# A change to a kernel

A Trainium2 kernel in raw Bass. Each change is traced through the code before it is run; then its result is given, and at the end why.

## The inputs

From the reference program:

~~~python
kernel_name = 'mk_flamingo_gated_d1_seqx_r2_7133c5'
~~~

The reference program's inputs, by name, type and shape:

~~~text
x: float32 [16, 256, 512]
ctx_1024: float32 [16, 256, 512]
g_xattn: float32 [1]
g_ffn: float32 [1]
L0_xattn_igate_kernel: float32 [1536, 8]
L0_xattn_igate_bias: float32 [8]
L0_xattn_fgate_kernel: float32 [1536, 8]
L0_xattn_fgate_bias: float32 [8]
L0_ffn_w_gate: float32 [2048, 512]
L0_ffn_w_up: float32 [2048, 512]
L0_ffn_w_down: float32 [512, 2048]
~~~

## The kernel

This version passes the check below. Parts that the changes do not touch are left out, as marked.

~~~python
from contextlib import ExitStack
import concourse.bass as bass
from concourse import mybir
F32 = mybir.dt.float32
F16 = mybir.dt.float16
BF16 = mybir.dt.bfloat16
ALU = mybir.AluOpType
ACT = mybir.ActivationFunctionType
AX_X = mybir.AxisListType.X
P = 128
MAGIC32 = 12582912.0
MAGIC16 = 1536.0
# ... lines 13 to 17 left out
STAT_K, RSTD_K, Q_K = 4, 2, 2
# ... lines 19 to 29 stand in the diff
    CH = 512
    NC = FF // CH
# ... lines 32 to 34 left out
    assert T == 2 and KD == 4 and NC == 4 and NH == 8 and KF == 16 and B % 2 == 0
    with ExitStack() as stack:
        def sb(name, shape, dt):
            return stack.enter_context(nc.sbuf_tensor(name, shape, dt))
        def psum(name, shape, dt):
            return stack.enter_context(nc.psum_tensor(name, shape, dt))
        def sem(name):
# ... lines 42 to 62 stand in the diff
        wprod = sb("wprod", [P, 3], F32)
# ... lines 64 to 67 left out
        mv = sb("mv", [P, T, 2], F32)
        lnv = sb("lnv", [P, T], F32)
        rstd = sb("rstd", [P, T], F32)
        q = sb("q", [P, T, D], F32)
        qT = [sb(f"qT{i}", [P, KD, S], F32) for i in range(2)]
        cT = [sb(f"cT{i}", [P, KD, S], F32) for i in range(2)]
# ... lines 74 to 98 left out
        x2 = [sb(f"x2_{i}", [P, T, D], F32) for i in range(2)]
# ... lines 100 to 111 left out
        xm = ysq
# ... lines 113 to 119 stand in the diff
        hmax = sb("hmax", [P, T], F32)
        hm1 = sb("hm1", [P, T], F32)
# ... lines 122 to 128 stand in the diff
        tp = psum("tp", [P, 512], F32)
# ... lines 130 to 144 stand in the diff
        gp_passed, dve_passed, pe_passed = sem("gp_passed"), sem("dve_passed"), sem("pe_passed")
        stat_step = sem("stat_step")
        rstd_step = sem("rstd_step")
# ... lines 148 to 166 left out
        g_full = sem("g_full")
        u_full = sem("u_full")
        g_free = sem("g_free")
        r2_ready = sem("r2_ready")
        h_done = sem("h_done")
# ... lines 172 to 175 left out
        def at(n, *batches):
            return isinstance(n, int) and n in batches
# ... lines 178 to 190 left out
        def token_use(n):
            return 10 if at(n, 0) else ITER * LAST + 7 if at(n, LAST) else ITER * n + 9
# ... lines 193 to 198 left out
        def alone(eng, passed):
# ... lines 200 to 207 stand in the diff
            step(None, 0, 1, 1)
# ... lines 209 to 213 left out
            step(LAST - 1, LAST, None, 0)
# ... lines 215 to 237 stand in the diff
                        sp.wait_ge(x2_ready[t], n - 1)
                sp.dma_start(xs[par][:, :, :], x[bass.ds(n, 1), :, :].rearrange("o (t p) d -> p (o t) d", p=P)).then_inc(x_in[par], 16)
                sp.dma_start(cx[par][:, :, :], ctx_in[bass.ds(n, 1), :, :].rearrange("o (t p) d -> p (o t) d", p=P)).then_inc(c_in[par], 16)
# ... lines 241 to 250 stand in the diff
                        store(b - 1, 1)
                    store(b, 0)
                if m is not None and n is not None and not at(m, LAST):
                    load(m + 1, 1 - par)
            schedule(sp, step)
            store(LAST, 1)
            for t in range(T):
                sp.wait_ge(out_done[t], 16 * B)
        @block.gpsimd
        def _(gp):
            nc.gpsimd.memset(ident[:, :], 0.0).then_inc(consts, 1)
            gp.wait_ge(consts, 1)
            nc.gpsimd.affine_select(out=ident[:, :], in_=ident[:, :], compare_op=ALU.not_equal, fill=1.0,
                                    base=0, pattern=[[-1, P]], channel_multiplier=1).then_inc(consts, 1)
            nc.gpsimd.memset(eps_ln[:, :], LN_EPS).then_inc(consts, 1)
            nc.gpsimd.memset(upper[:, :], 1.0).then_inc(consts, 1)
            nc.gpsimd.memset(ones[:, :], 1.0).then_inc(consts, 1)
            nc.gpsimd.memset(zeros8[:, :], 0.0).then_inc(consts, 1)
            for i in range(2):
# ... lines 270 to 300 stand in the diff
                        dv = dmat[:, 2 * p + e, 0:3:2, :]
                        nc.gpsimd.affine_select(out=dv, in_=dv, compare_op=ALU.is_ge, fill=0.0, base=0,
                                                pattern=[[0, 2], [1, P]], channel_multiplier=-1).then_inc(d_ready, 1)
                    if p == 1:
                        gp.wait_ge(c_in[npar], loads_of(n, npar))
                        if not at(n, 0):
                            gp.wait_ge(tp_full, head_use(n - 1, NP - 1) + 1)
# ... lines 308 to 345 stand in the diff
                if not (isinstance(k, int) and k < 2):
                    act.wait_ge(h_done, k - 1)
                nc.scalar.activation(relu[:, c % 2, :], gb[c % 2][:, :], ACT.Relu).then_inc(g_free, 1)
                act.wait_ge(g_free, k + 1)
                nc.scalar.activation(relu[:, c % 2, :], relu[:, c % 2, :], ACT.Square).then_inc(r2_ready, 1)
            def columns(m, i, dst, t):
                act.wait_ge(a_full[t], column_use(m, i) + 1)
                nc.scalar.activation(dst[:, :, t * P:(t + 1) * P],
                                     ab[t][:, :].rearrange("p (k s) -> p k s", s=P), ACT.Copy).then_inc(a_free[t], 1)
            def hidden_cols(b, t):
                act.wait_ge(a_full[0], hidden_use(b, t) + 1)
                if not (at(b, 0) and t == 0):
                    act.wait_ge(y_full, 2 * b + t)
                nc.scalar.activation(hqT[:, 0:KF // 2, :], abh[0].rearrange("p (k s) -> p k s", s=P), ACT.Copy,
                                     bias=-MAGIC16).then_inc(a_free[0], 1)
            def tokens(n, npar):
                for t in range(T):
                    act.wait_ge(a_full[t], token_use(n) + 1)
                    nc.scalar.activation(xqT[npar][:, t, :, :], abh[t][:, 0:D].rearrange("p (k s) -> p k s", s=P), ACT.Copy,
                                         bias=-MAGIC16).then_inc(a_free[t], 1)
# ... lines 366 to 368 left out
            def exponentials(n, p, npar):
                act.wait_ge(a_full[p % 2], exponent_use(n, p // 2) + 1)
                for e in range(2):
# ... lines 372 to 374 left out
                    last = nc.scalar.activation(dmat[:, hd, 2, :], eb[:, P:S], ACT.Exp, bias=a[npar][:, 1, hd:hd + 1])
                last.then_inc(a_free[p % 2], 1)
            def heads(n, p):
# ... lines 378 to 380 left out
                nc.scalar.activation(ysb[:, :, 2 * p:2 * p + 2, :],
                                     tp[:, 0:T * 2 * VW].rearrange("p (t e v) -> p t e v", t=T, e=2),
                                     ACT.Copy).then_inc(tp_free, 1)
            def rstd_of(variances, logs, out_tile, step_sem, base):
                nc.scalar.activation(logs, variances, ACT.Ln, bias=eps_ln[:, :]).then_inc(step_sem, 1)
                act.wait_ge(step_sem, base + 1)
                nc.scalar.activation(out_tile, logs, ACT.Exp, scale=-0.5).then_inc(step_sem, 1)
            def step(b, n, m, par):
                npar = 1 - par
                prev = b is not None and not at(b, 0)
# ... lines 391 to 440 stand in the diff
                if n is not None:
                    heads(n, 3)
                    act.wait_ge(tp_free, head_use(n, NP - 1) + 1)
# ... lines 444 to 456 stand in the diff
                    act.wait_ge(rms_step, 2 * n + 1)
# ... lines 458 to 472 stand in the diff
                    act.wait_ge(ln2_step, LN2_K * n + 12)
                    nc.scalar.activation(xq[:, 1, :], xm[:, 1, :], ACT.Copy, scale=qs[:, 1:2], bias=MAGIC16).then_inc(xq_ready, 1)
                if m is not None:
                    act.wait_ge(gate_step, GATE_K * m + 1)
                    nc.scalar.activation(eabs[:, :, :], nabs[:, :, :], ACT.Exp).then_inc(gate_act, 1)
                    act.wait_ge(gate_act, 2 * m + 1)
# ... lines 479 to 496 stand in the diff
        def _(dve):
            def weight_scale(m):
                base = WINV[m] - 3
                dve.wait_ge(total_done, m + 1)
                nc.vector.tensor_reduce(wmean[:, m:m + 1], yb[:, 0:4], axis=AX_X, op=ALU.add).then_inc(winv_step, 1)
                dve.wait_ge(winv_step, base + 1)
                nc.vector.tensor_scalar(wmean[:, m:m + 1], wmean[:, m:m + 1], 1.0 / (FF * D), QUANT_EPS,
                                        ALU.mult, ALU.max).then_inc(winv_step, 1)
                dve.wait_ge(winv_step, base + 2)
# ... lines 506 to 532 stand in the diff
                dve.wait_ge(u_full, k + 1)
                nc.vector.tensor_tensor(h[t][:, c * CH:(c + 1) * CH], relu[:, c % 2, :], ub[c % 2][:, :],
                                        ALU.mult).then_inc(h_done, 1)
            def hidden_max(b, t, part):
                split = (3, 2)[t]
                first, last = ((0, split), (split, NC))[part]
                dve.wait_ge(h_done, 8 * b + 4 * t + last)
                nc.vector.tensor_reduce(hmaxes[:, t, part:part + 1], h[t][:, first * CH:last * CH], axis=AX_X, op=ALU.max,
                                        apply_absolute_value=True).then_inc(quant_step, 1)
            def quantise_hidden(b, t, par):
# ... lines 543 to 547 left out
                nc.vector.tensor_scalar(hm1[:, t:t + 1], hmax[:, t:t + 1], c3[par][:, t:t + 1], QUANT_EPS,
                                        ALU.mult, ALU.max).then_inc(quant_step, 1)
# ... lines 550 to 552 left out
                nc.vector.tensor_scalar(hqs[:, t:t + 1], rhm[:, t:t + 1], c3[par][:, t:t + 1], 127.0,
# ... lines 554 to 560 stand in the diff
                    nc.vector.tensor_scalar(hq[:, half], h[t][:, half], hqs[:, t:t + 1], MAGIC16, ALU.mult, ALU.add).then_inc(quant_step, 1)
                nc.vector.tensor_scalar(dq[:, t:t + 1], hm1[:, t:t + 1], wprod[:, 2:3], None, ALU.mult).then_inc(quant_step, 1)
            def hidden_cols(b, t):
                dve.wait_ge(a_full[1], hidden_use(b, t) + 1)
                if not (at(b, 0) and t == 0):
                    dve.wait_ge(y_full, 2 * b + t)
                nc.vector.tensor_scalar(hqT[:, KF // 2:KF, :], abh[1].rearrange("p (k s) -> p k s", s=P), MAGIC16, None,
                                        ALU.subtract).then_inc(a_free[1], 1)
# ... lines 569 to 576 left out
            def attention_stats(m, par):
                dve.wait_ge(x_in[par], loads_of(m, par))
                for t in range(T):
                    nc.vector.bn_stats(st[:, t, :], xs[par][:, t, :]).then_inc(stat_step, 1)
                for t in range(T):
                    dve.wait_ge(stat_step, STAT_K * m + 1 + t)
                    alone(dve, dve_passed)
                    nc.vector.bn_aggr(mv[:, t, :], st[:, t, :]).then_inc(stat_step, 1)
            def attention_norm(m, par):
                dve.wait_ge(rstd_step, RSTD_K * (m + 1))
                dve.wait_ge(stat_step, STAT_K * (m + 1))
                for t in range(T):
                    nc.vector.tensor_scalar(q[:, t, :], xs[par][:, t, :], mv[:, t, 0:1], rstd[:, t:t + 1],
                                            ALU.subtract, ALU.mult).then_inc(q_ready, 1)
# ... lines 591 to 624 left out
            def weigh(n, hd):
                dve.wait_ge(a_full[hd % 2], score_use(n, hd // 2) + 1)
                dve.wait_ge(d_ready, NH * n + hd + 1)
                dh = dmat[:, hd, :, :].rearrange("p c s -> p (c s)")
                nc.vector.scalar_tensor_tensor(dh, ab[hd % 2][:, 0:3 * P], HD ** -0.5, dh,
                                               ALU.mult, ALU.mult).then_inc(a_free[hd % 2], 1)
# ... lines 631 to 651 left out
            def scale_heads(n):
                dve.wait_ge(rms_step, 2 * n + 2)
                nc.vector.scalar_tensor_tensor(scl[:, :, :], rz[:, :, :], tanhs[:, 0:1], rn[:, :, :],
                                               ALU.mult, ALU.mult).then_inc(post_step, 1)
                dve.wait_ge(post_step, POST_K * n + 9)
                for t in range(T):
                    nc.vector.tensor_tensor(yo[:, t, :].rearrange("p (h d) -> p h d", d=HD), ysb[:, t, :, 0:HD],
                                            scl[:, t, :, None].to_broadcast([P, NH, HD]), ALU.mult).then_inc(post_step, 1)
            def residual(n, npar):
                dve.wait_ge(post_step, POST_K * n + 10)
                if not at(n, 0, 1):
                    dve.wait_ge(o_ready, 2 * n - 2)
                nc.vector.tensor_tensor(x2[npar][:, 0, :], yo[:, 0, :], xs[npar][:, 0, :], ALU.add).then_inc(x2_ready[0], 1)
# ... lines 665 to 698 left out
            def step(b, n, m, par):
                npar = 1 - par
                prev = b is not None and not at(b, 0)
                first = n is None and m is not None
                second = b is None and n is not None
                if b is not None:
                    hidden(b, 0, 0)
                    hidden(b, 0, 1)
                    if prev:
# ... lines 708 to 780 stand in the diff
                    quantise_tokens(n, npar)
                if m is not None:
# ... lines 783 to 794 stand in the diff
                    cumulative(m, par)
                if b is not None:
                    hidden(b, 1, 3)
# ... lines 798 to 811 stand in the diff
                        output(b, 0, par)
            schedule(dve, step)
            hidden_cols(LAST, 1)
            output(LAST, 1, LAST % 2)
# ... lines 816 to 848 stand in the diff
                        last = nc.tensor.matmul(bank[c % 2][:, :], xqT[par][:, t, d, :], w[:, d, c * CH:(c + 1) * CH],
                                                start=(d == 0), stop=(d == KD - 1))
                    last.then_inc(full, 1)
            def hidden_transposes(b, t):
                use = hidden_use(b, t)
                for e in range(2):
                    pe.wait_ge(quant_step, QUANT_K * (2 * b + t) + QUANT_K - 2 + e)
                    pe.wait_ge(a_free[e], use)
                    for s in range(KF // 2):
                        piece = e * KF // 2 + s
                        last = nc.tensor.transpose(abh[e][:, s * P:(s + 1) * P], hq[:, piece * P:(piece + 1) * P], identh[:, :])
                    last.then_inc(a_full[e], 1)
            def down(b, t, first, last, between=None):
                for c in range(first, last):
                    if c == 0 and not (at(b, 0) and t == 0):
# ... lines 864 to 869 stand in the diff
                    if between is not None:
                        between(c - first)
            def scores(n, hd, npar):
                e, kd = hd % 2, hd // 2
                rows = slice(HD * e, HD * (e + 1))
                pe.wait_ge(a_free[e], score_use(n, kd))
                nc.tensor.matmul(ab[e][:, 0:S], cT[npar][rows, kd, 0:P], qT[npar][rows, kd, 0:S], start=True, stop=True)
                nc.tensor.matmul(ab[e][:, S:S + P], cT[npar][rows, kd, P:S], qT[npar][rows, kd, P:S], start=True, stop=True).then_inc(a_full[e], 1)
            def heads_out(n, p, npar):
                pe.wait_ge(values_ready, n + 1)
                pe.wait_ge(tp_free, head_use(n, p))
                for e in range(2):
# ... lines 882 to 887 left out
                    last = nc.tensor.matmul(o1, dmat[:, hd, 2, :], values[:, 1, hd, :], start=False, stop=True)
# ... lines 889 to 941 left out
            def token_columns(n):
                for t in range(T):
# ... lines 944 to 948 left out
                    for kd in range(KD):
                        last = nc.tensor.transpose(abh[t][:, kd * P:(kd + 1) * P], xq[:, t, kd * P:(kd + 1) * P], identh[:, :])
                    last.then_inc(a_full[t], 1)
            def step(b, n, m, par):
                npar = 1 - par
                prev = b is not None and not at(b, 0)
                first = n is None and m is not None
                second = b is None and n is not None
                third = at(b, 0)
                if b is not None and not third:
                    chunk(b, 0, 0, par)
                if n is not None:
                    pe.wait_ge(max_step, MAX_K * (n + 1))
                    pe.wait_ge(mid_ready, n + 1)
# ... lines 963 to 970 stand in the diff
                if b is not None:
# ... lines 972 to 980 left out
                if n is not None and not third:
                    exponents(n, 2, npar)
# ... lines 983 to 1010 stand in the diff
                    scores(n, 7, npar)
# ... lines 1012 to 1023 stand in the diff
                    hidden_transposes(b, 0)
# ... lines 1025 to 1029 left out
                if b is not None:
                    down(b, 0, 0, KF // 4)
                    down(b, 0, KF // 4, KF // 2, None if m is None else lambda i: gate_products(m, par, i, i + 1))
                elif m is not None:
                    gate_products(m, par, 0, KD)
                if m is not None:
                    q_columns(m, par)
# ... lines 1037 to 1045 stand in the diff
                if m is not None:
# ... lines 1047 to 1049 left out
                if m is not None:
# ... lines 1051 to 1073 stand in the diff
    gated_block(nc, *args, out)
    r = run_bass_kernel_spmd(nc, [arrays], core_ids=[0])
    return r.results[0]["out_0"]
~~~

## The check

Each version is built for the chip and then run in the instruction-level simulator with its race detector on. The run must end, and the outputs must be finite and agree with the reference within bounds. A version can fail by a data race, a semaphore race, a deadlock, NaN or inf, wrong values, a read of memory that it has not written, or a refusal by the build. The simulator fills memory that was never written with NaN and refuses most reads of bytes that still belong to an earlier tile.

## Change 1, to the kernel above

~~~diff
--- before.py
+++ after.py
@@ -19,11 +19,11 @@
 GATE_K, MAX_K, POST_K, LN2_K = 3, 4, 11, 16
 QUANT_K = 9
 GATES, CUMSUM, A_ROWS, MAX_COLS = 0, 1, 2, 3
-def gated_block(nc, x, ctx_in, g_xattn, g_ffn, wi, bi, wf, bf, w_gate, w_up, w_down, out):
+def gated_block(nc, x, ctx_in, small_in, w_gate, w_up, w_down, out):
     B, S, D = x.shape
-    NH = wi.shape[1]
+    NH = 8
     HD = D // NH
-    FF = w_gate.shape[0]
+    FF = w_gate.shape[1]
     T = S // P
     KD = D // P
     KF = FF // P
@@ -42,21 +42,21 @@
             return stack.enter_context(nc.semaphore(name))
         ident = sb("ident", [P, P], F32)
         identh = sb("identh", [P, P], F16)
-        identb = sb("identb", [P, P], BF16)
         upper = sb("upper", [P, P], F32)
         ones = sb("ones", [P, P], F32)
         zeros8 = sb("zeros8", [NH, S], F32)
         pick = sb("pick", [72, NH, P], BF16)
         eps_ln = sb("eps_ln", [P, 1], F32)
         eps_rms = sb("eps_rms", [P, 1], F32)
-        gk = sb("gk", [P, 3 * KD, 2 * NH], F32)
-        gbias = sb("gbias", [P, T, 2 * NH], F32)
-        tanhs = sb("tanhs", [P, 2], F32)
+        small = sb("small", [P, small_in.shape[1]], F32)
+        gk = small[:, 0:3 * KD * 2 * NH].rearrange("p (c g) -> p c g", g=2 * NH)
+        gbias = small[:, 3 * KD * 2 * NH:(3 * KD + T) * 2 * NH].rearrange("p (t g) -> p t g", t=T)
+        tanhs = small[:, (3 * KD + T) * 2 * NH:(3 * KD + T) * 2 * NH + 2]
+        minus_magic = sb("minus_magic", [P, 1], F32)
         wgT = sb("wgT", [P, KD, FF], BF16)
         wuT = sb("wuT", [P, KD, FF], BF16)
         wdT = sb("wdT", [P, KF, D], BF16)
         stage = [sb(f"stage{i}", [P, FF * D // P], F32) for i in range(2)]
-        rounded = sb("rounded", [P, 2, FF], BF16)
         asum = sb("asum", [P, 3, 4], F32)
         wmean = sb("wmean", [P, 3], F32)
         winv = sb("winv", [P, 3], F32)
@@ -113,7 +113,7 @@
         xq = sb("xq", [P, T, D], F16)
         xqT = [sb(f"xqT{i}", [P, T, KD, P], BF16) for i in range(2)]
         h = [stage[1][:, FF * t:FF * (t + 1)] for t in range(T)]
-        relu = stage[1][:, FF * 2:FF * 2 + 2 * CH].rearrange("p (i c) -> p i c", i=2)
+        relu = sb("relu", [P, 2, CH], F32)
         ot = [stage[1][:, FF * 2 + 2 * CH + D * t:FF * 2 + 2 * CH + D * (t + 1)] for t in range(T)]
         hqT = stage[1][:, FF * 3:FF * 3 + FF // 2].bitcast(BF16).rearrange("p (k s) -> p k s", s=P)
         hmaxes = sb("hmaxes", [P, T, 2], F32)
@@ -122,7 +122,7 @@
         rhm = sb("rhm", [P, T], F32)
         hqs = sb("hqs", [P, T], F32)
         dq = sb("dq", [P, T], F32)
-        hq = stage[0][:, 0:FF // 2].bitcast(F16)
+        hq = sb("hq", [P, FF], F16)
         gb = [psum(f"gb{i}", [P, CH], F32) for i in range(2)]
         ub = [psum(f"ub{i}", [P, CH], F32) for i in range(2)]
         yb = psum("yb", [P, D], F32)
@@ -130,15 +130,14 @@
         ab = [psum(f"ab{i}", [P, 512], F32) for i in range(2)]
         abh = [ab[i][:, :].bitcast(F16) for i in range(2)]
         w_in = [[sem(f"w_in{m}_{i}") for i in range(4)] for m in range(3)]
-        small_in = sem("small_in")
+        small_ready = sem("small_ready")
         consts = sem("consts")
         asum_done = [sem(f"asum_done{i}") for i in range(2)]
         total_done = sem("total_done")
         winv_step = sem("winv_step")
-        w_scaled = [sem(f"w_scaled{i}") for i in range(2)]
-        w_round = [sem(f"w_round{i}") for i in range(2)]
-        wt_full = sem("wt_full")
-        wt_free = sem("wt_free")
+        w_scaled = [sem(f"w_scaled{m}") for m in range(3)]
+        w_low = sem("w_low")
+        w_ready = [sem(f"w_ready{m}") for m in range(3)]
         tanh_done = sem("tanh_done")
         x_in = [sem(f"x_in{i}") for i in range(2)]
         c_in = [sem(f"c_in{i}") for i in range(2)]
@@ -200,8 +199,14 @@
             eng.sem_inc(passed, 1)
         PW = FF * D // P // 4
         WINV, WSUM = (3, 6, 11), (1, 4, 9)
-        def wt_bank(g):
-            return (gb + ub)[g % 4][:, :].bitcast(BF16)
+        def weight_piece(m, i):
+            return stage[m % 2][:, PW * i:PW * (i + 1)]
+        def ternary_piece(m, i):
+            if m == 2:
+                return wdT[:, KD * i:KD * (i + 1), :]
+            return (wgT, wuT)[m][:, :, CH * i:CH * (i + 1)]
+        def by_rows(piece):
+            return piece.rearrange("p (k c) -> p k c", k=KD)
         block = stack.enter_context(nc.Block())
         def schedule(eng, step):
             step(None, None, 0, 0)
@@ -215,23 +220,18 @@
             step(LAST, None, None, 1)
         @block.sync
         def _(sp):
+            sp.dma_start(small[:, :], small_in).then_inc(small_ready, 16)
             sp.dma_start(xs[0][:, :, :], x[0].rearrange("(t p) d -> p t d", p=P)).then_inc(x_in[0], 16)
             sp.dma_start(cx[0][:, :, :], ctx_in[0].rearrange("(t p) d -> p t d", p=P)).then_inc(c_in[0], 16)
-            for i, (kern, bias) in enumerate(((wi, bi), (wf, bf))):
-                sp.dma_start(gk[:, :, i * NH:(i + 1) * NH], kern.rearrange("(c p) h -> p c h", p=P)).then_inc(small_in, 16)
-                for t in range(T):
-                    sp.dma_start(gbias[:, t, i * NH:(i + 1) * NH],
-                                 bias.rearrange("(o h) -> o h", o=1).to_broadcast([P, NH])).then_inc(small_in, 16)
-            for i, g in enumerate((g_xattn, g_ffn)):
-                sp.dma_start(tanhs[:, i:i + 1], g.rearrange("(o h) -> o h", o=1).to_broadcast([P, 1])).then_inc(small_in, 16)
-            def weights(m, w):
-                wv = w.rearrange("(r p) d -> p r d", p=P)
-                sv = stage[m % 2][:, :].rearrange("p (r d) -> p r d", d=w.shape[1])
-                rows = w.shape[0] // P // 4
-                for i in range(4):
+            def weights(m, w, first, last):
+                wv = w.rearrange("(k p) f -> p k f", p=P)
+                for i in range(first, last):
                     if m == 2:
-                        sp.wait_ge(w_round[i % 2], i // 2 + 1)
-                    sp.dma_start(sv[:, rows * i:rows * (i + 1), :], wv[:, rows * i:rows * (i + 1), :]).then_inc(w_in[m][i], 16)
+                        sp.wait_ge(w_ready[0], i + 1)
+                        src = wv[:, KD * i:KD * (i + 1), :]
+                    else:
+                        src = wv[:, :, CH * i:CH * (i + 1)]
+                    sp.dma_start(by_rows(weight_piece(m, i)), src).then_inc(w_in[m][i], 16)
             def load(n, par):
                 if not (isinstance(n, int) and n < 2):
                     for t in range(T):
@@ -241,10 +241,11 @@
             def store(b, t):
                 sp.wait_ge(o_ready, 2 * b + t + 1)
                 sp.dma_start(out[bass.ds(b, 1), t * P:(t + 1) * P, :].rearrange("o p d -> p (o d)"), ot[t][:, :]).then_inc(out_done[t], 16)
-            weights(0, w_gate)
+            weights(0, w_gate, 0, 4)
+            weights(1, w_up, 0, 2)
             load(1, 1)
-            weights(1, w_up)
-            weights(2, w_down)
+            weights(1, w_up, 2, 4)
+            weights(2, w_down, 0, 4)
             def step(b, n, m, par):
                 if b is not None:
                     if not at(b, 0):
@@ -270,31 +271,27 @@
                 nc.gpsimd.memset(mparts[i][:, :], 0.0).then_inc(consts, 1)
             nc.gpsimd.memset(pick[:, :, :], 0.0).then_inc(consts, 1)
             nc.gpsimd.memset(eps_rms[:, :], RMS_EPS).then_inc(consts, 1)
+            nc.gpsimd.memset(minus_magic[:, :], -MAGIC32).then_inc(consts, 1)
             nc.gpsimd.memset(values[:, :, :, HD:VW], 1.0).then_inc(consts, 1)
-            gp.wait_ge(consts, 11)
+            gp.wait_ge(consts, 12)
             nc.gpsimd.affine_select(out=upper[:, :], in_=upper[:, :], compare_op=ALU.is_ge, fill=0.0,
                                     base=0, pattern=[[1, P]], channel_multiplier=-1).then_inc(consts, 1)
             for part in range(3):
-                gp.wait_ge(consts, 12 + part)
+                gp.wait_ge(consts, 13 + part)
                 nc.gpsimd.affine_select(out=pick[:, :, :], in_=pick[:, :, :], compare_op=ALU.not_equal, fill=1.0,
                                         base=-32 * part, pattern=[[-1, NH], [0, P]], channel_multiplier=1).then_inc(consts, 1)
             nc.gpsimd.tensor_copy(identh[:, :], ident[:, :]).then_inc(consts, 1)
-            nc.gpsimd.tensor_copy(identb[:, :], ident[:, :]).then_inc(consts, 1)
-            gp.wait_ge(small_in, 16 * 8)
+            gp.wait_ge(small_ready, 16)
             nc.gpsimd.tensor_tensor(gk[:, KD:2 * KD, :], gk[:, KD:2 * KD, :], gk[:, 2 * KD:3 * KD, :], ALU.add).then_inc(consts, 1)
             def scale_weight(m, i):
                 gp.wait_ge(winv_step, WINV[m])
-                w = stage[m % 2][:, PW * i:PW * (i + 1)]
-                nc.gpsimd.tensor_scalar(w, w, winv[:, m:m + 1], MAGIC32, ALU.mult, ALU.add).then_inc(w_scaled[0], 1)
+                w = weight_piece(m, i)
+                nc.gpsimd.tensor_scalar(w, w, winv[:, m:m + 1], MAGIC32, ALU.mult, ALU.add).then_inc(w_scaled[m], 1)
             def step(b, n, m, par):
                 if n is None:
-                    if m is not None:
-                        scale_weight(0, 0)
                     return
                 npar = 1 - par
                 for p in range(NP):
-                    if b is None and p == 2:
-                        scale_weight(0, 2)
                     gp.wait_ge(a_free[p % 2], exponent_use(n, p // 2) + 1)
                     alone(gp, gp_passed)
                     for e in range(2):
@@ -308,38 +305,40 @@
                         alone(gp, gp_passed)
                         nc.gpsimd.tensor_copy(values[:, :, :, 0:HD],
                                               cx[npar][:, :, :].rearrange("p t (h d) -> p t h d", d=HD)).then_inc(values_ready, 1)
+                    if b is None:
+                        scale_weight(0, p)
+                if at(b, 0):
+                    scale_weight(2, 0)
+                    scale_weight(2, 1)
                 if b is None:
                     scale_weight(1, 0)
-                    scale_weight(1, 2)
+                    scale_weight(1, 1)
                 gp.wait_ge(post_step, POST_K * n + 11)
                 if not at(n, 0, 1):
                     gp.wait_ge(o_ready, 2 * n - 2)
                 nc.gpsimd.tensor_tensor(x2[npar][:, 1, :], yo[:, 1, :], xs[npar][:, 1, :], ALU.add).then_inc(x2_ready[1], 1)
                 if b is None:
-                    scale_weight(2, 0)
-                    scale_weight(2, 2)
+                    scale_weight(1, 2)
+                    scale_weight(1, 3)
             schedule(gp, step)
         @block.scalar
         def _(act):
-            act.wait_ge(small_in, 16 * 8)
+            act.wait_ge(small_ready, 16)
             nc.scalar.activation(tanhs[:, :], tanhs[:, :], ACT.Tanh).then_inc(tanh_done, 1)
             nc.scalar.preload_act_table_set("natural_log_exp_and_others")
-            def magnitudes(m, i):
-                before = 4 * m + i - 2
+            def magnitudes(m, i, before):
                 act.wait_ge(w_in[m][i], 16)
-                if before > 0:
+                if before:
                     act.wait_ge(asum_done[1], before)
-                nc.scalar.activation(x2[1][:, :, :].rearrange("p t d -> p (t d)").bitcast(BF16), stage[m % 2][:, PW * i:PW * (i + 1)],
-                                     ACT.Abs, accum_out=asum[:, m, i:i + 1]).then_inc(asum_done[1], 1)
+                nc.scalar.activation(wdT[:, 0:KD, :], by_rows(weight_piece(m, i)), ACT.Abs, accum_out=asum[:, m, i:i + 1]).then_inc(asum_done[1], 1)
             def scale_weight(m, i):
                 act.wait_ge(winv_step, WINV[m])
-                w = stage[m % 2][:, PW * i:PW * (i + 1)]
-                nc.scalar.activation(w, w, ACT.Copy, scale=winv[:, m:m + 1], bias=MAGIC32).then_inc(w_scaled[1], 1)
-            def round_weight(m, i):
-                k = 4 * m + i
-                act.wait_ge(w_scaled[1], 2 * m + i // 2 + 1)
-                act.wait_ge(wt_full, 2 * (k - 1))
-                nc.scalar.activation(rounded[:, 1, :], stage[m % 2][:, PW * i:PW * (i + 1)], ACT.Copy, bias=-MAGIC32).then_inc(w_round[1], 1)
+                w = weight_piece(m, i)
+                nc.scalar.activation(w, w, ACT.Copy, scale=winv[:, m:m + 1], bias=MAGIC32).then_inc(w_scaled[m], 1)
+            def sign_weight(m, i, scaled):
+                act.wait_ge(w_scaled[m], scaled)
+                nc.scalar.activation(ternary_piece(m, i), by_rows(weight_piece(m, i)), ACT.Sign,
+                                     bias=minus_magic[:, :]).then_inc(w_ready[m], 1)
             def relu_square(b, t, c):
                 k = 8 * b + 4 * t + c
                 act.wait_ge(g_full, k + 1)
@@ -391,50 +390,49 @@
                 first = n is None and m is not None
                 second = b is None and n is not None
                 third = at(b, 0)
-                if third:
-                    round_weight(2, 3)
-                elif b is not None:
+                if b is not None and not third:
                     relu_square(b, 0, 0)
                 if n is not None:
                     exponentials(n, 0, npar)
                     exponentials(n, 1, npar)
-                if second:
-                    scale_weight(0, 1)
-                if third:
+                if third or second:
                     exponentials(n, 2, npar)
                     exponentials(n, 3, npar)
+                if third:
                     relu_square(b, 0, 0)
                 if b is not None:
                     relu_square(b, 0, 1)
+                if third:
+                    magnitudes(2, 0, 4)
                 if prev:
                     hidden_cols(b - 1, 1)
                 if b is not None:
                     relu_square(b, 0, 2)
-                if n is not None and not third:
+                if third:
+                    magnitudes(2, 1, 5)
+                if n is not None and not third and not second:
                     exponentials(n, 2, npar)
                     exponentials(n, 3, npar)
                 if second:
-                    scale_weight(0, 3)
-                    for i in range(4):
-                        magnitudes(1, i)
+                    sign_weight(0, 0, 1)
+                    magnitudes(1, 0, 2)
                 if first:
                     act.wait_ge(consts, 3)
-                if m is not None:
+                if m is not None and not second:
                     act.wait_ge(stat_step, STAT_K * m + 4)
                     rstd_of(mv[:, :, 1], lnv[:, :], rstd[:, :], rstd_step, RSTD_K * m)
                 if n is not None:
                     exp_minus_max(n, npar)
                     heads(n, 0)
-                if second:
-                    for i in range(4):
-                        magnitudes(2, i)
                 if b is not None:
                     relu_square(b, 0, 3)
+                if third:
+                    magnitudes(2, 2, 6)
+                    magnitudes(2, 3, 7)
                 if n is not None:
                     heads(n, 1)
                     if second:
-                        scale_weight(1, 1)
-                        round_weight(1, 1)
+                        sign_weight(0, 1, 2)
                     heads(n, 2)
                 if b is not None:
                     relu_square(b, 1, 0)
@@ -444,13 +442,21 @@
                     for t in range(T):
                         nc.scalar.activation(ysq[:, t, :].rearrange("p (h d) -> p h d", d=HD), ysb[:, t, :, 0:HD],
                                              ACT.Square).then_inc(sq_ready, 1)
+                if third:
+                    scale_weight(2, 2)
+                    scale_weight(2, 3)
+                    sign_weight(2, 0, 4)
+                    sign_weight(2, 1, 4)
                 if b is not None:
                     relu_square(b, 1, 1)
                     hidden_cols(b, 0)
+                if third:
+                    sign_weight(2, 2, 4)
+                    sign_weight(2, 3, 4)
                 if second:
-                    for t in range(T):
-                        columns(m, 0, cT[par], t)
-                    scale_weight(1, 3)
+                    magnitudes(1, 2, 3)
+                    act.wait_ge(stat_step, STAT_K * m + 4)
+                    rstd_of(mv[:, :, 1], lnv[:, :], rstd[:, :], rstd_step, RSTD_K * m)
                 if n is not None:
                     act.wait_ge(post_step, POST_K * n + 8)
                     nc.scalar.activation(lz[:, :, :], zz2[:, :, :], ACT.Ln, bias=eps_rms[:, :]).then_inc(rms_step, 1)
@@ -458,15 +464,13 @@
                     nc.scalar.activation(rz[:, :, :], lz[:, :, :], ACT.Exp, scale=-0.5).then_inc(rms_step, 1)
                 if b is not None:
                     relu_square(b, 1, 2)
-                if m is not None and not second:
+                if second:
+                    sign_weight(0, 2, 3)
+                if m is not None:
                     for t in range(T):
                         columns(m, 0, cT[par], t)
-                if m is not None:
                     for t in range(T):
                         columns(m, 1, qT[par], t)
-                if second:
-                    round_weight(1, 3)
-                    scale_weight(2, 1)
                 if n is not None:
                     act.wait_ge(ln2_step, LN2_K * n + 4)
                     rstd_of(mv2[:, :, 1], lnv2[:, :], rstd2[:, :], ln2_act, 2 * n)
@@ -479,18 +483,17 @@
                     nc.scalar.activation(lpe[:, :, :], eabs[:, :, :], ACT.Ln, bias=1.0).then_inc(gate_act, 1)
                 if b is not None:
                     relu_square(b, 1, 3)
+                if first:
+                    magnitudes(0, 2, 0)
                 if second:
-                    scale_weight(2, 3)
-                if first:
-                    magnitudes(0, 2)
-                    magnitudes(0, 3)
+                    sign_weight(0, 3, 4)
                 if n is not None:
                     tokens(n, npar)
-                if second:
-                    round_weight(2, 1)
                 if m is not None:
                     act.wait_ge(max_step, MAX_K * m + 2)
                     nc.scalar.activation(mparts[par][32:32 + NH, :], mres[:, :], ACT.Copy).then_inc(mid_ready, 1)
+                if first:
+                    magnitudes(0, 3, 1)
             schedule(act, step)
             hidden_cols(LAST, 1)
         @block.vector
@@ -506,27 +509,14 @@
                 nc.vector.reciprocal(winv[:, m:m + 1], wmean[:, m:m + 1]).then_inc(winv_step, 1)
             def magnitudes(m, i):
                 dve.wait_ge(w_in[m][i], 16)
-                nc.vector.tensor_reduce(asum[:, m, i:i + 1], stage[m % 2][:, PW * i:PW * (i + 1)], axis=AX_X, op=ALU.add,
+                nc.vector.tensor_reduce(asum[:, m, i:i + 1], weight_piece(m, i), axis=AX_X, op=ALU.add,
                                         apply_absolute_value=True).then_inc(asum_done[0], 1)
-            def round_weight(m, i):
-                k = 4 * m + i
-                dve.wait_ge(w_scaled[i % 2], 2 * m + i // 2 + 1)
-                if k >= 2:
-                    dve.wait_ge(wt_full, 2 * (k - 1))
-                nc.vector.tensor_scalar(rounded[:, i % 2, :], stage[m % 2][:, PW * i:PW * (i + 1)], MAGIC32, None,
-                                        ALU.subtract).then_inc(w_round[i % 2], 1)
-            def weight_cols(m, i):
-                for e in range(2):
-                    g = 8 * m + 2 * i + e
-                    dve.wait_ge(wt_full, g + 1)
-                    if m < 2:
-                        r0 = 4 * i + 2 * e
-                        dst = (wgT if m == 0 else wuT)[:, :, r0 * P:(r0 + 2) * P].rearrange("p k (r s) -> p r k s", s=P)
-                        src = wt_bank(g).rearrange("p (r k s) -> p r k s", r=2, k=KD)
-                    else:
-                        dst = wdT[:, 8 * e:8 * e + 8, i * P:(i + 1) * P]
-                        src = wt_bank(g).rearrange("p (k s) -> p k s", s=P)
-                    nc.vector.tensor_scalar(dst, src, -1.0, 1.0, ALU.max, ALU.min).then_inc(wt_free, 1)
+            def round_weight(i):
+                dve.wait_ge(w_scaled[1], i + 1)
+                nc.vector.tensor_scalar(ternary_piece(1, i), by_rows(weight_piece(1, i)), MAGIC32, -1.0,
+                                        ALU.subtract, ALU.max).then_inc(w_low, 1)
+                dve.wait_ge(w_low, i + 1)
+                nc.vector.tensor_scalar(ternary_piece(1, i), ternary_piece(1, i), 1.0, None, ALU.min).then_inc(w_ready[1], 1)
             def hidden(b, t, c):
                 k = 8 * b + 4 * t + c
                 dve.wait_ge(r2_ready, k + 1)
@@ -554,7 +544,6 @@
                                         ALU.mult, ALU.mult).then_inc(quant_step, 1)
                 dve.wait_ge(quant_step, k + 4)
                 if at(b, 0) and t == 0:
-                    dve.wait_ge(w_round[0], 5)
                     dve.wait_ge(winv_step, WINV[2] + 1)
                 for e in range(2):
                     half = slice(e * FF // 2, (e + 1) * FF // 2)
@@ -708,73 +697,64 @@
                         hidden_cols(b - 1, 1)
                 if n is not None:
                     negated_max(n)
-                if m is not None:
+                if m is not None and not second:
                     attention_stats(m, par)
                 if b is not None:
                     hidden(b, 0, 2)
-                if second:
-                    round_weight(0, 0)
-                    round_weight(0, 1)
-                    weight_cols(0, 0)
                 if n is not None:
                     weigh(n, 0)
                     weigh(n, 1)
-                if second:
-                    round_weight(0, 2)
-                    weight_cols(0, 1)
-                    round_weight(0, 3)
                 if prev:
                     output(b - 1, 1, npar)
                 if n is not None:
                     weigh(n, 2)
                     weigh(n, 3)
                     if second:
-                        weight_cols(0, 2)
-                if m is not None:
+                        magnitudes(1, 1)
+                if m is not None and not second:
                     attention_norm(m, par)
                 if b is not None:
                     hidden_max(b, 0, 0)
                 if n is not None:
                     weigh(n, 4)
                     weigh(n, 5)
+                if first:
+                    magnitudes(0, 0)
+                if b is not None:
+                    hidden(b, 0, 3)
+                if n is not None:
+                    weigh(n, 6)
+                    weigh(n, 7)
+                    if at(b, 0):
+                        weight_scale(2)
+                        dve.wait_ge(winv_step, WINV[2])
+                        dve.wait_ge(tanh_done, 1)
+                        nc.vector.scalar_tensor_tensor(wprod[:, 2:3], wmean[:, 2:3], 1.0 / 127.0, tanhs[:, 1:2],
+                                                       ALU.mult, ALU.mult).then_inc(winv_step, 1)
+                if b is not None:
+                    quantise_hidden(b, 0, par)
+                    hidden(b, 1, 0)
+                if n is not None:
+                    normaliser(n, npar)
                 if second:
-                    weight_cols(0, 3)
+                    attention_stats(m, par)
+                    magnitudes(1, 3)
+                    attention_norm(m, par)
+                if b is not None:
+                    hidden_cols(b, 0)
+                    hidden(b, 1, 1)
+                if n is not None:
+                    if at(n, 0):
+                        dve.wait_ge(tanh_done, 1)
+                    scale_heads(n)
+                    residual(n, npar)
+                if second:
                     weight_scale(1)
                     dve.wait_ge(winv_step, WINV[1])
                     nc.vector.tensor_tensor(wprod[:, 0:1], wmean[:, 0:1], wmean[:, 0:1], ALU.mult).then_inc(winv_step, 1)
                     dve.wait_ge(winv_step, WINV[1] + 1)
                     nc.vector.tensor_tensor(wprod[:, 1:2], wprod[:, 0:1], wmean[:, 1:2], ALU.mult).then_inc(winv_step, 1)
                     dve.wait_ge(winv_step, WINV[1] + 2)
-                if first:
-                    magnitudes(0, 0)
-                    magnitudes(0, 1)
-                if b is not None:
-                    hidden(b, 0, 3)
-                if n is not None:
-                    weigh(n, 6)
-                    weigh(n, 7)
-                if second:
-                    round_weight(1, 0)
-                    weight_cols(1, 0)
-                    round_weight(1, 2)
-                if b is not None:
-                    quantise_hidden(b, 0, par)
-                    hidden(b, 1, 0)
-                if n is not None:
-                    normaliser(n, npar)
-                if second:
-                    weight_cols(1, 1)
-                    weight_scale(2)
-                    dve.wait_ge(winv_step, WINV[2])
-                    dve.wait_ge(tanh_done, 1)
-                    nc.vector.scalar_tensor_tensor(wprod[:, 2:3], wmean[:, 2:3], 1.0 / 127.0, tanhs[:, 1:2],
-                                                   ALU.mult, ALU.mult).then_inc(winv_step, 1)
-                if b is not None:
-                    hidden_cols(b, 0)
-                    hidden(b, 1, 1)
-                if n is not None:
-                    scale_heads(n)
-                    residual(n, npar)
                 if b is not None:
                     hidden(b, 1, 2)
                 if n is not None:
@@ -783,12 +763,12 @@
                     gates_in(m)
                 if b is not None and m is not None:
                     output(b, 0, par)
+                if second:
+                    round_weight(0)
                 if m is not None:
-                    if second:
-                        weight_cols(1, 2)
                     log_forget(m)
                 if second:
-                    round_weight(2, 0)
+                    round_weight(1)
                 if b is not None:
                     hidden_max(b, 1, 0)
                 if m is not None:
@@ -798,14 +778,11 @@
                 if m is not None:
                     running_max(m, par)
                 if first:
+                    magnitudes(0, 1)
                     weight_scale(0)
                 if second:
-                    weight_cols(1, 3)
-                    weight_cols(2, 0)
-                    round_weight(2, 2)
-                    weight_cols(2, 1)
-                    weight_cols(2, 2)
-                    weight_cols(2, 3)
+                    round_weight(2)
+                    round_weight(3)
                 if b is not None:
                     quantise_hidden(b, 1, par)
                     if m is None:
@@ -816,33 +793,20 @@
         @block.tensor
         def _(pe):
             def weight_total(m):
-                pe.wait_ge(asum_done[0], 2)
-                pe.wait_ge(asum_done[1], 4 * m + 2)
+                pe.wait_ge(asum_done[0], (2, 4, 4)[m])
+                pe.wait_ge(asum_done[1], (2, 4, 8)[m])
                 if m == 0:
                     pe.wait_ge(consts, 18)
                 else:
                     pe.wait_ge(winv_step, WSUM[m - 1])
                 nc.tensor.matmul(yb[:, 0:4], ones[:, :], asum[:, m, :], start=True, stop=True).then_inc(total_done, 1)
-            def weight_columns(m, i, between=None):
-                pe.wait_ge(w_round[i % 2], 2 * m + i // 2 + 1)
-                for e in range(2):
-                    g = 8 * m + 2 * i + e
-                    if g >= 4:
-                        pe.wait_ge(wt_free, g - 3)
-                    for s in range(8):
-                        piece = e * 8 + s
-                        last = nc.tensor.transpose(wt_bank(g)[:, s * P:(s + 1) * P], rounded[:, i % 2, piece * P:(piece + 1) * P], identb[:, :])
-                        if s == 7:
-                            last.then_inc(wt_full, 1)
-                        if between is not None:
-                            between(piece)
             def chunk(b, t, c, par, first=0, last=2):
                 k = 8 * b + 4 * t + c
                 if c == 0:
                     pe.wait_ge(a_free[t], token_use(b) + 1)
+                for bank, w, full, free, ready in ((gb, wgT, g_full, g_free, w_ready[0]), (ub, wuT, u_full, h_done, w_ready[1]))[first:last]:
                     if at(b, 0) and t == 0:
-                        pe.wait_ge(wt_free, 24)
-                for bank, w, full, free in ((gb, wgT, g_full, g_free), (ub, wuT, u_full, h_done))[first:last]:
+                        pe.wait_ge(ready, c + 1)
                     if not (isinstance(k, int) and k < 2):
                         pe.wait_ge(free, k - 1)
                     for d in range(KD):
@@ -864,6 +828,8 @@
                         pe.wait_ge(o_ready, 2 * b + t)
                     if c % (KF // 2) == 0:
                         pe.wait_ge(a_free[c // (KF // 2)], hidden_use(b, t) + 1)
+                    if at(b, 0) and t == 0 and c % KD == 0:
+                        pe.wait_ge(w_ready[2], c // KD + 1)
                     done = nc.tensor.matmul(yb[:, :], hqT[:, c, :], wdT[:, c, :], start=(c == 0), stop=(c == KF - 1))
                     if c == KF - 1:
                         done.then_inc(y_full, 1)
@@ -963,8 +929,6 @@
                     exponents(n, 0, npar)
                     exponents(n, 1, npar)
                 if third:
-                    weight_columns(2, 2)
-                    weight_columns(2, 3)
                     exponents(n, 2, npar)
                     exponents(n, 3, npar)
                     chunk(b, 0, 0, par)
@@ -983,28 +947,19 @@
                     exponents(n, 3, npar)
                 if b is not None:
                     chunk(b, 0, 3, par)
-                if second:
-                    weight_columns(0, 0)
                 if prev:
                     down(b - 1, 1, 0, KF // 2)
                 if n is not None:
                     scores(n, 0, npar)
                     scores(n, 1, npar)
-                if second:
-                    weight_columns(0, 1)
                 if prev:
                     down(b - 1, 1, KF // 2, KF)
                 if n is not None:
                     scores(n, 2, npar)
                     scores(n, 3, npar)
-                    if second:
-                        weight_columns(0, 2)
                     heads_out(n, 0, npar)
                     scores(n, 4, npar)
                     scores(n, 5, npar)
-                if second:
-                    weight_columns(0, 3)
-                    weight_total(1)
                 if n is not None:
                     heads_out(n, 1, npar)
                     scores(n, 6, npar)
@@ -1012,12 +967,11 @@
                     heads_out(n, 2, npar)
                 if b is not None:
                     chunk(b, 1, 0, par)
-                if second:
-                    weight_columns(1, 0)
                 if n is not None:
                     heads_out(n, 3, npar)
                 if second:
-                    weight_columns(1, 1)
+                    weight_total(1)
+                if third:
                     weight_total(2)
                 if b is not None:
                     chunk(b, 1, 1, par)
@@ -1037,9 +991,7 @@
                 if b is not None:
                     down(b, 0, KF // 2, KF // 2 + 1)
                     down(b, 0, KF // 2 + 1, KF, None if m is None else lambda i: gate_products(m, par, KD + 2 * i, KD + 2 * i + 2))
-                elif second:
-                    weight_columns(1, 2, lambda i: gate_products(m, par, KD + i, KD + i + 1))
-                elif first:
+                elif m is not None:
                     gate_products(m, par, KD, T * 2 * KD)
                 if b is not None and m is not None:
                     chunk(b, 1, 3, par)
@@ -1051,23 +1003,27 @@
                     a_rows(m, par)
                 if first:
                     weight_total(0)
-                if second:
-                    weight_columns(1, 3)
-                    weight_columns(2, 0)
-                    weight_columns(2, 1)
             schedule(pe, step)
             hidden_transposes(LAST, 1)
             down(LAST, 1, 0, KF)
-_INS = ["x", "ctx_1024", "g_xattn", "g_ffn", "L0_xattn_igate_kernel", "L0_xattn_igate_bias",
-        "L0_xattn_fgate_kernel", "L0_xattn_fgate_bias", "L0_ffn_w_gate", "L0_ffn_w_up", "L0_ffn_w_down"]
+_INS = ["x", "ctx_1024", "small", "w_gate", "w_up", "w_down"]
 def kernel(**inputs):
     import numpy as np
     import concourse.bacc as bacc
     from concourse.bass_utils import run_bass_kernel_spmd
     nc = bacc.Bacc("TRN2", target_bir_lowering=False, num_devices=1)
+    laid = {name: np.asarray(a) for name, a in inputs.items()}
+    heads = laid["L0_xattn_igate_bias"].shape[0]
+    kernels = np.concatenate([laid["L0_xattn_igate_kernel"], laid["L0_xattn_fgate_kernel"]], axis=1)
+    kernels = kernels.reshape(-1, P, 2 * heads).transpose(1, 0, 2).reshape(P, -1)
+    biases = np.concatenate([laid["L0_xattn_igate_bias"], laid["L0_xattn_fgate_bias"]] * 2
+                            + [laid["g_xattn"], laid["g_ffn"]]).reshape(1, -1)
+    laid["small"] = np.concatenate([kernels, np.broadcast_to(biases, (P, biases.shape[1]))], axis=1)
+    for name in ("w_gate", "w_up", "w_down"):
+        laid[name] = laid["L0_ffn_" + name].T
     arrays, args = {}, []
     for name in _INS:
-        a = np.ascontiguousarray(inputs[name])
+        a = np.ascontiguousarray(laid[name])
         arrays[f"in_{name}"] = a
         args.append(nc.dram_tensor(f"in_{name}", a.shape, mybir.dt.from_np(a.dtype), kind="ExternalInput").ap())
     out = nc.dram_tensor("out_0", inputs["x"].shape, F32, kind="ExternalOutput").ap()
~~~

### Trace

1. The hunks in order.
- Signature: `small_in` replaces six inputs, `NH = 8`, `FF = w_gate.shape[1]`.
- Buffers: `identb` and `rounded` go. `small` holds `gk`, `gbias` and `tanhs`. `minus_magic` is new, and `relu` and `hq` leave the stages.
- Semaphores: `small_ready`, three `w_scaled`, `w_low` and three `w_ready` replace the rounding and transpose semaphores.
- Helpers: `weight_piece`, `ternary_piece`, `by_rows`.
- SP: one small DMA, and weights loaded by column or row pieces.
- GpSimd: constant counts and the places of `scale_weight`.
- ACT: magnitudes dump into `wdT`, and `Sign` makes the ternary weights for m = 0 and 2.
- DVE: `round_weight` for m = 1. Statistics, norm and weight scales move.
- PE: weight transposes go, totals move, and chunk and down wait on `w_ready`.
- Host: weights are transposed and the small inputs packed.

2. Do the packed shapes match? `assert` gives KD = 4, KF = 16, T = 2. The two kernels concatenate to [1536, 16], then go to [12, 128, 16] and [128, 192]. Biases give 32 columns and the gates 2. `gk` takes 0:192, `gbias` 192:224, `tanhs` 224:226. Index (c, g) keeps row c*128+p, and each bias repeats for T = 2. Match. The tanh and the GpSimd add on `gk` touch disjoint columns, each after `small_ready` 16.

3. Do the weight pieces match? The host gives gate and up as [512, 2048], down as [2048, 512]. PW is 2048. For m < 2 the source is [P, 4, 512], columns 512i onward, and the destination is `by_rows` [P, 4, 512]. The ternary piece is `wgT[:, :, 512i:512i+512]`, the columns chunk c = i reads. For m = 2, piece i holds rows k = 4i..4i+3 and goes to `wdT[:, 4i:4i+4, :]`; `down` waits `c // KD + 1`. Shapes and indices agree.

4. Space, per partition: `small` 904 replaces 768+128+8 = 904. `relu` +4096, `hq` +4096, `minus_magic` +4 face `rounded` -8192 and `identb` -256, before padding. There is no growth.

5. Constants. The `minus_magic` memset makes 11, the values memset 12. Then `upper` 13, `pick` 14 to 16, `identh` 17, `gk` 18. The waits 12 and 13+part match, and PE's 18 still means everything. `eps_ln` keeps count 3 and `eps_rms` 10. Small waits in omitted lines are not visible. `identh` is first needed for tokens, behind `weight_total(0)` and its 18. `minus_magic` reaches ACT through `w_scaled[0]`, posted by GpSimd after its wait for 12.

6. Sum counts. `asum_done[0]` gets (0,0), (0,1), (1,1), (1,3): 2, 4, 4. `asum_done[1]` gets (0,2), (0,3), (1,0), (1,2), then four of m = 2: 2, 4, 8. The PE tuples match. The `before` values run 0,1,2,3,4,5,6,7, exactly the count before each call, so the dump into `wdT[:, 0:KD, :]` is ordered against itself.

7. `winv_step`. m = 0 ends at 3. m = 1 runs 4, 5, 6, then 7 and 8 for `wprod`. m = 2 has base 8, giving 9, 10, 11, then 12. `WINV`, `WSUM` and quantise's wait for 12 agree. Can `down(0,0)` overwrite `yb` before the m = 2 reduce? Its `o_ready` wait is skipped, but `w_ready[2]` >= 1 follows sign, scale and winv 11, which follows the reduce.

8. First step. DVE calls `magnitudes(0,1)` after `running_max`, and ACT calls `magnitudes(0,3)` after the `mres` copy, which waits `max_step` 2 from DVE. PE's `weight_total(0)` comes after `a_rows`. DVE blocks on the total only after posting its sums. No cycle.

9. Second step (n = 0, m = 1). ACT does all four exponentials first; PE issues exponents 2 and 3 before scores. GpSimd p = 0 gets `a_free` and winv 3, and scales piece 0; ACT's `sign_weight(0,0,1)` proceeds. At p = 1 GpSimd copies values before scaling piece 1, so `heads_out(0)` is fed, and `sign_weight(0,1,2)` depends only on that loop. Is the moved norm circular? DVE reaches `attention_stats` after `normaliser`; ACT has by then issued heads 3, squares and `magnitudes(1,2)`, and waits `stat_step` 8. Statistics then permit rstd, and DVE finishes `attention_norm`. PE at `weight_total(1)` needs DVE's (1,3), which precedes the norm and needs nothing printed later on PE. The column transposes follow. Closed.

10. `scale_weight(1,0)` on GpSimd waits winv 6 before making `x2_ready[1]`. Does DVE need that first? `residual` writes only half 0 and waits `post_step` 10; `weight_scale(1)` follows before the LN2 work. No cycle. `round_weight(0..3)` then wait `w_scaled[1]` 1..4, and GpSimd posts 3 and 4 after its residual.

11. Down DMA: piece i waits `w_ready[0]` i+1, posted in order by ACT signs 0..3. Sign i is the last reader of that stage piece, and earlier DVE reads precede through asum, total and winv. SP must pass all four before `load(2)`, which serves the third step, while the signs sit in the second. No cycle.

12. Third step (b = 0, n = 1). ACT's m = 2 sums wait only `w_in[2]` and `asum_done[1]`. PE's `weight_total(2)` stands after `heads_out(3)` and `chunk(0,1,0)`. The chunk has k = 4 and needs `g_free` 3 and `h_done` 3, both from chunk 2. DVE's `weight_scale(2)` follows weigh 7, which `heads_out(3)` needs. ACT reaches `scale_weight(2,2)` after heads 3 and the squares. GpSimd scales pieces 0 and 1 after its p loop. `w_scaled[2]` has two incrementing engines, but signs wait the full 4, so the order cannot matter. Hidden columns need quantise's winv 12 and no sign. Signs 2 and 3 follow, and `down` waits 3 and 4. Closed.

13. Stage 1 overwrites. `h[0]` lies in piece 0. Its write for chunk c follows `u_full`, from a matmul after `w_ready[1]` c+1 >= 1. `h[1]` is piece 1, written after PE passed chunk 3's wait for 4. `ot` lies in piece 2 and `hqT` in piece 3, both later still. `hq` leaving stage 0 makes its removed `w_round` wait unnecessary.

14. Values. Scaled data is MAGIC plus an integer. `Sign` with bias -MAGIC gives sign of that integer, equal to clipping to -1..1. DVE subtracts, takes max with -1, stores BF16, waits `w_low`, then takes min with 1; BF16 rounding of a large positive cannot cross 1. Is `Sign` legal with a [P, 1] bias? The Trainium skill's ScalarE page allows a per-partition bias and lists sign among 1-ULP functions. Whether the preloaded set has sign it does not say; it says the back end puts a load before an activation needing one.

15. Removed tanh cover: `scale_heads` at n = 0 gains `tanh_done`, as does `wprod[:, 2:3]`. The gate/up banks lose only their transpose users among printed lines, and chunks k < 2 start there fresh.

16. The riskiest new access is the down-weight DMA into stage 0 with the dump into `wdT`. It closes by `sp.wait_ge(w_ready[0], i + 1)` and `act.wait_ge(w_scaled[m], scaled)` with 4. No fault was met; the residual doubt is omitted lines. The forecast is a pass.

Verdict before the run: it passes the check (chance of passing: 87 in 100).

### Result

The version passed the check. It also gave the right result on a Trainium2 chip.

## Why change 1 passed

A near version deadlocked:

~~~text
DeadlockException: Deadlock detected!
simulate(): machine quiescent with 25 timeline(s) still parked — deadlock:
  Core 0: DVE waits for PL, PL waits for DVE.
  The program has branches, so an instruction said to be still to come may never run.
  Core 0: DVE is stuck at I-1519 (TensorScalarPtr, kernel.py:618): d_ready (Sem148) is 12 and must be >= 13. PL I-263 (TensorScalarAffineSelect, kernel.py:299) would add 1, but comes 3 instructions after I-258, where PL is stuck; 35 more instructions would add to it.
  Core 0: PL is stuck at I-258 (TensorScalarPtr, kernel.py:289): winv_step
~~~

From that version to this one:

~~~diff
--- before.py
+++ after.py
@@ -308,7 +308,7 @@
                     if b is None:
                         scale_weight(0, p)
-                    if at(b, 0) and p == 1:
-                        scale_weight(2, 0)
-                        scale_weight(2, 1)
+                if at(b, 0):
+                    scale_weight(2, 0)
+                    scale_weight(2, 1)
                 if b is None:
                     scale_weight(1, 0)
~~~

The easiest place to break is the third step (b = 0, n = 1), where GpSimd both posts `d_ready` for every head and scales pieces 0 and 1 of the down weight. `scale_weight(2, ...)` begins with `gp.wait_ge(winv_step, WINV[m])`, that is 11. DVE posts 9 to 11 in `weight_scale(2)`, which it issues only after `weigh(n, 6)` and `weigh(n, 7)`. Each `weigh` waits for `d_ready` at `NH * n + hd + 1`.

The passing version puts the two calls under `if at(b, 0):` after the `p` loop. GpSimd has then issued the selects of all eight heads, and DVE can reach 16 for head 7.

The near version made the calls inside the loop at `p == 1`. Only heads 0 to 3 had been posted, so `d_ready` was 8 + 4 = 12. DVE stopped at "must be >= 13", which is `weigh(1, 4)`. The message puts the next select 3 instructions after I-258, where PL is stuck on `winv_step`. The message is cut before the value, but with `d_ready` at 12 the only calls between the selects of heads 3 and 4 that wait on `winv_step` are the two `scale_weight(2, ...)`, and both wait for 11. `winv_step` could be no higher than 8, the end of the m = 1 work.

The rule is from the code and the message: a wait placed in an in-order stream must not precede the increments its own producer needs.

The trace in hindsight. Step 12 decided it: "GpSimd scales pieces 0 and 1 after its p loop", with `weight_scale(2)` after weigh 7. It did not write out the link through `d_ready`, 12 against 13, and step 16 named another access as the riskiest.

Step 15 is false where it says that `scale_heads` "gains `tanh_done`, as does `wprod[:, 2:3]`": that product already had `dve.wait_ge(tanh_done, 1)` and only moved with it.

Steps 5, 9 and 15 leaned on left-out lines. Step 14 left open whether the preloaded table set holds sign. The pass does not say which set holds it, but the build and the simulator accepted `Sign` with a per-partition bias, and the separate chip run gave the right result too. No second fault was named.

To carry over. When scaling work that waits on another engine's result is put into a producer's loop, list what that other engine still needs from the later trips of the loop before it can post the result.
